# A change to a kernel

A Trainium2 kernel in raw Bass. Each change is traced through the code before it is run; then its result is given, and at the end why.

## The inputs

From the reference program:

~~~python
kernel_name = 'mk_metaformer_d1_conv_nchw384_r4_bbacc4'
~~~

The reference program's inputs, by name, type and shape:

~~~text
x: float32 [4, 96, 56, 56]
L0_conv_xl: float32 [1]
L0_conv_qkv_w: float32 [288, 96]
L0_conv_proj_w: float32 [96, 96]
L0_conv_proj_b: float32 [96]
L0_ffn_gate_w: float32 [96, 4]
L0_ffn_gate_b: float32 [4]
L0_ffn_w1: float32 [4, 96, 384]
L0_ffn_b1: float32 [4, 384]
L0_ffn_w2: float32 [4, 384, 96]
L0_ffn_b2: float32 [4, 96]
~~~

## The kernel

This version passes the check below. Parts that the changes do not touch are left out, as marked.

~~~python
from contextlib import ExitStack
import numpy as np
import concourse.bass as bass
from concourse import mybir
F32 = mybir.dt.float32
F16 = mybir.dt.float16
I32 = mybir.dt.int32
ALU = mybir.AluOpType
ACT = mybir.ActivationFunctionType
AX = mybir.AxisListType
B, C, H, W = 4, 96, 56, 56
SP = 8
G = H // SP
GP = G + 2
N = G * G
K9 = 3 * GP
PT = 2 * W
TU = SP * W // PT
UT = TU * PT
T = G * TU
IMG = H * W
TOK = B * IMG
HEADS = 8
HD = C // HEADS
HALF = 64
ZONE = 32
GROUPS = HEADS * ZONE // 128
E = 4
HID = 4 * C
CH = HID // 128
CB = C + 1
WS = 64.0
BANK = 512
NEG = -1.0e30
AW = GP * GP + GP
CE = C + E
XC = CE + 1
XR = C + G
NLOG = K9 + E
HALF_T = (0, 16, T)
SLOTS = G * E
ALL = B * SLOTS
FW = UT + 128 - PT
NTMP = 4
def constants():
# ... lines 46 to 54 left out
    table = np.concatenate([np.eye(128), centre, onehot, zone, below, rank], axis=1)
    inner = np.zeros((GP, GP))
    inner[1:-1, 1:-1] = 1.0
    row = np.concatenate([inner.reshape(-1), np.zeros(AW - GP * GP)])[None]
    cells = ((np.arange(IMG) % W) // SP)[None, :] == np.arange(G)[:, None]
# ... lines 60 to 67 stand in the diff
        def sem(name):
            return ctx.enter_context(nc.semaphore(name))
        tab = sb("tab", [128, table.shape[1]])
# ... lines 71 to 74 left out
        ident = cut(128)
# ... lines 76 to 79 left out
        zeros = sb("zeros", [PT, XC])
# ... lines 81 to 91 left out
        b2_st = sb("b2_st", [1, E * C])
        b2_hl = sb("b2_hl", [128, E * C], F16)
        b2_low = sb("b2_low", [1, E * C], F16)
        xt = sb("xt", [PT, B, T, XC])
        xch = sb("xch", [XR, IMG])
# ... lines 97 to 100 left out
        cellw = sb("cellw", [PT, T, G])
        st2 = sb("st2", [PT, T, 6])
        mom2 = sb("mom2", [PT, 5, T])
        rstd2 = sb("rstd2", [PT, T])
        mr = sb("mr", [PT, T])
# ... lines 106 to 108 left out
        sfw = sb("sfw", [XR, G, NLOG])
# ... lines 110 to 128 left out
        xs = sb("xs", [PT, T, C])
        x16 = sb("x16", [PT, T, 2, C], F16)
        xhl = sb("xhl", [CB, 2, 2, IMG], F16)
        gl = sb("gl", [PT, 2, T, E])
        gs = sb("gs", [PT, 3, T])
# ... lines 134 to 140 stand in the diff
        w1_st = stage[0:CB, 0:E * HID]
        w2_st = stage[:, E * HID:E * HID + E * CH * C]
        ps = ctx.enter_context(nc.psum_tensor("ps", [128, 8, BANK], F32))
        names = """
# ... lines 145 to 151 stand in the diff
            side_done side_act side_dve z_done hh_ready h_ready hl_ready y_done y_read sum_done
            norm1_step norm2_step attn_step gate_step weights_step""".split()
        S = {n: sem(n) for n in names}
        Y, SIDE = 6, 7
# ... lines 156 to 187 stand in the diff
            return "side_" + READER[v[1]]
        def reads_up_to(v):
            return sum(reader_of(u) == reader_of(v) for u, _ in visits[0:number[v] + 1])
# ... lines 191 to 196 stand in the diff
        def half_tiles(k):
            return HALF_T[k], HALF_T[k + 1]
        def project_rows(k):
            return (range(0, 5), range(5, G))[k]
        @block.sync
        def _(sp):
            def load_tokens(b):
                for part, t0, t1 in (("a", 0, T // 2), ("b", T // 2, T)):
                    sp.dma_start(xt[:, b, t0:t1, :], xtok[:, b, t0:t1, :]).then_inc(S[f"x{part}_in{b}"], 16)
            def load_channels(b):
# ... lines 207 to 223 stand in the diff
                                 rows_of(b, r)[:, :, 0:C]).then_inc(S["out_stored"], 16)
            sp.wait_ge(S["out_stored"], B * G * 16)
        @block.gpsimd
# ... lines 227 to 238 stand in the diff
                pool.wait_ge(S["aff_ready"], b + 1)
                pool.tensor_tensor(affr[:], aff[:], rstd1[:].unsqueeze(2).to_broadcast([PT, T, K9]), ALU.mult
                                   ).then_inc(S["affr_ready"], 1)
# ... lines 242 to 245 left out
            def tokens_low(b, r):
                pool.wait_ge(S["xs_ready"], b * G + r + 1)
                pool.wait_ge(S["xhi_ready"], b * G + r + 1)
                rows = slice(r * TU, (r + 1) * TU)
                pool.tensor_tensor(x16[:, rows, 1, :], xs[:, rows, :], x16[:, rows, 0, :], ALU.subtract
                                   ).then_inc(S["xlo_ready"], 1)
            def add_expert(i):
                b, slot = divmod(i, SLOTS)
                rows = rows_of(b, slot // E)[:, :, 0:C]
                pool.wait_ge(S["y_read"], i + 1)
                if i > 0:
# ... lines 257 to 290 stand in the diff
            def split_weights():
                act.wait_ge(S["weights_in"], 64)
                act.activation(w1_hi[:], w1_st, ACT.Copy, scale=WS).then_inc(S["w_hi"], 1)
                act.activation(w2_hi[:].rearrange("p a c -> p (a c)"), w2_st, ACT.Copy, scale=WS
                               ).then_inc(S["w_hi"], 1)
                act.activation(b2_hl[0:1, :], b2_st[:], ACT.Copy, scale=WS).then_inc(S["w_hi"], 1)
            def cells_centred(b):
                bank = opened((b, "CEN", 0))
                for i in range(3):
                    ins = act.copy(sfw[0:C, :, i * GP:(i + 1) * GP],
                                   bank[0:C, i * GP:(i + G) * GP].rearrange("p (r j) -> p r j", j=GP))
                ins.then_inc(S["side_act"], 1)
# ... lines 303 to 325 left out
            def heads_turned(b):
                bank = opened((b, "HET", 0))
                act.copy(aoT[0:C, 0:GP * GP].rearrange("p (i j) -> p i j", j=GP)[:, 1:G + 1, 1:G + 1],
                         bank[0:C, 0:N].rearrange("p (i j) -> p i j", j=G)).then_inc(S["side_act"], 1)
            def projected(b, k):
                rows = project_rows(k)
                bank = opened((b, "PRO", k))
                units = slice(rows[0], rows[-1] + 1)
                act.copy(so[0:ZONE, units, :], bank[0:ZONE, 0:len(rows) * CE].rearrange("p (n c) -> p n c", c=CE)
# ... lines 335 to 352 stand in the diff
                bank = opened((b, "TRN", r))
                if r == 0 and b >= 2:
                    act.wait_ge(S["z_done"], (b - 1) * SLOTS)
                act.copy(xhl[0:C, b % 2, :, r * UT:(r + 1) * UT],
                         bank[0:C, 0:UT].bitcast(F16).rearrange("p (h n) -> p h n", h=2)).then_inc(S["side_act"], 1)
# ... lines 358 to 360 left out
            def side_read(v):
                b, kind, k = v
                if kind == "CEN":
                    cells_centred(b)
                elif kind == "AFT":
                    affinities_turned(b, k)
                elif kind == "SUPT":
                    super_turned(b)
                elif kind == "PRT":
                    probabilities_turned(b)
                elif kind == "HET":
                    heads_turned(b)
                elif kind == "PRO":
                    projected(b, k)
                elif kind == "TRN":
                    tokens_turned(b, k)
            def hidden_high(i):
# ... lines 378 to 387 stand in the diff
                    act.wait_ge(S["weights_set"], 1)
# ... lines 389 to 395 stand in the diff
            split_weights()
            affinities_turned(0, 0)
# ... lines 398 to 401 left out
            attention_exponentials(0)
            probabilities_turned(0)
# ... lines 404 to 445 stand in the diff
                def __init__(self, name):
                    self.sem, self.n = S[name], 0
                def mark(self, ins):
                    ins.then_inc(self.sem, 1)
# ... lines 450 to 471 left out
            def variance(s, st, m, eps):
                s.mark(dve.tensor_tensor(m[:, 0, :], st[:, :, 1], st[:, :, 4], ALU.subtract))
                s.link(dve.tensor_tensor(m[:, 1, :], st[:, :, 2], st[:, :, 5], ALU.add))
                s.mark(dve.scalar_tensor_tensor(out=m[:, 2, :], in0=m[:, 0, :], scalar=0.25, in1=m[:, 0, :],
                                                op0=ALU.mult, op1=ALU.mult))
# ... lines 477 to 487 stand in the diff
            def deviation_begin(b):
                dve.wait_ge(S["affr_ready"], b)
                n1.settle()
                variance(n1, st1, mom1, 1e-6).then_inc(S["var_ready"], 1)
# ... lines 492 to 500 stand in the diff
                                  ALU.mult).then_inc(S["cell_ready"], 1)
            def cells_summed(b):
                bank = opened((b, "SF", 0))
                dve.tensor_copy(sg[:].rearrange("p (i j) -> p i j", j=GP)[:, 1:G + 1, 1:G + 1],
                                bank[0:C, 0:N].rearrange("p (i j) -> p i j", j=G)).then_inc(S["side_dve"], 1)
            def logits(b, k):
                t0, t1 = half_tiles(k)
                if b > 0 and k == 0:
                    dve.wait_ge(S["aff_hi"], 2 * b)
                    dve.wait_ge(S["aff_lo"], b)
                    dve.wait_ge(S["affr_ready"], b)
                z = opened((b, "LOG", k))[0:PT, 0:(t1 - t0) * NLOG].rearrange("p (t n) -> p t n", n=NLOG)
                n1.mark(dve.tensor_tensor(aff[:, t0:t1, :], z[:, :, 0:K9], per_token(rc[:, t0:t1], K9), ALU.mult))
                dve.tensor_copy(xt[:, b, t0:t1, C:CE], z[:, :, K9:NLOG]).then_inc(S["side_dve"], 1)
            def affinity_peaks():
                n1.settle()
                n1.mark(dve.tensor_reduce(affs[:, 0, :], aff[:], AX.X, ALU.max))
# ... lines 518 to 531 left out
                dve.tensor_tensor(affr[:], aff[:], per_token(rstd1[:], K9), ALU.mult).then_inc(S["affr_ready"], 1)
# ... lines 533 to 580 left out
            def pixel_statistics(b, r):
                dve.wait_ge(S["side_dve"], reads_up_to((b, "PIX", r)))
                for t in range(r * TU, (r + 1) * TU):
                    ins = dve.bn_stats(st2[:, t, :], xt[:, b, t, 0:C])
                n2.mark(ins)
# ... lines 586 to 589 left out
            def pixel_deviation(b):
                if b > 0:
                    dve.wait_ge(S["xs_ready"], b * G)
# ... lines 593 to 598 stand in the diff
                g = gl[:, b % 2, :, :]
                if b >= 2:
                    dve.wait_ge(S["y_read"], (b - 1) * SLOTS)
                n2.settle()
                gt.link(dve.tensor_tensor(g, xt[:, b, :, C:CE], over_experts(rstd2[:]), ALU.mult))
                gt.link(dve.tensor_tensor(g, g, gate_bb[0:PT, :].unsqueeze(1).to_broadcast([PT, T, E]), ALU.add))
                gt.link(dve.tensor_reduce(gs[:, 0, :], g, AX.X, ALU.max))
                dve.tensor_tensor(g, g, over_experts(gs[:, 0, :]), ALU.subtract).then_inc(S["gate_shifted"], 1)
            pair = gc[:].rearrange("p t (e j) -> p t e j", e=E)
            def gate_probabilities(b):
                g = gl[:, b % 2, :, :]
                dve.wait_ge(S["gate_exp"], b + 1)
                gt.link(dve.tensor_reduce(gs[:, 1, :], g, AX.X, ALU.add))
                gt.link(dve.reciprocal(gs[:, 1, :], gs[:, 1, :]))
                gt.link(dve.tensor_tensor(g, g, over_experts(gs[:, 1, :]), ALU.mult))
            def gate_pairs(b):
# ... lines 615 to 618 left out
            def gate_ranks(b):
# ... lines 620 to 622 left out
            def gate_chosen(b):
# ... lines 624 to 644 left out
            def side_read(v):
# ... lines 646 to 664 left out
            def low_part(i):
                dve.wait_ge(S["h_ready"], i + 1)
# ... lines 667 to 673 stand in the diff
                r, e = divmod(slot, E)
                dve.wait_ge(S["y_done"], i + 1)
# ... lines 676 to 679 left out
                dve.tensor_tensor(tmp[:, i % NTMP, :, :],
                                  ps[0:PT, Y, 0:TU * C].rearrange("p (t c) -> p t c", c=C),
                                  gl[:, b % 2, r * TU:(r + 1) * TU, e].unsqueeze(2).to_broadcast([PT, TU, C]),
                                  ALU.mult).then_inc(S["y_read"], 1)
            dve.memset(zeros[:], 0.0).then_inc(S["zeros_set"], 1)
            dve.memset(sg[:], 0.0).then_inc(S["zeros_set"], 1)
            dve.memset(b2_hl[:], 0.0).then_inc(S["zeros_set"], 1)
# ... lines 687 to 693 stand in the diff
            dve.tensor_copy(gate_c[:], ps[0:C, 0, 0:E]).then_inc(S["gatew_set"], 1)
            dve.wait_ge(S["gatew_set"], 1)
            dve.tensor_copy(sfw[0:C, :, K9:NLOG], gate_c[:].unsqueeze(1).to_broadcast([C, G, E])
                            ).then_inc(S["gatew_set"], 1)
            dve.wait_ge(S["gatew_done"], 2)
            dve.tensor_copy(wproj_sb[:, C:CE], ps[0:CB, 1, 0:E]).then_inc(S["gatew_set"], 1)
# ... lines 700 to 702 left out
            affinity_peaks()
            affinity_shift()
            affinity_sums(0)
# ... lines 706 to 777 stand in the diff
                u = before_in_bank(v)
# ... lines 779 to 816 stand in the diff
                o = bank((b, "AFT", k))
                for j in range(min(2, G - 2 * k) * TU):
                    ins = pe.transpose(o[0:3 * ZONE, j * PT // 2:(j + 1) * PT // 2].bitcast(F16),
                                       aff16[:, 2 * k * TU + j, :], ident16[0:PT, 0:PT])
                ins.then_inc(S["side_done"], 1)
# ... lines 822 to 837 left out
            def scores(b):
                pe.wait_ge(S["side_dve"], reads_up_to((b, "QKV", 0)))
                o = bank((b, "SCO", 0))
                for g in range(GROUPS):
                    for h in range(4):
                        ins = pe.matmul(o[g * HALF:(g + 1) * HALF, h * N:(h + 1) * N], qm[:, g, h, :], kk[:, g, :],
# ... lines 844 to 863 left out
            def project(b, k):
# ... lines 865 to 867 left out
                for n, r in enumerate(project_rows(k)):
                    ins = pe.matmul(o[0:ZONE, n * CE:(n + 1) * CE], aoT[:, r * GP:r * GP + ZONE], wproj_sb[:],
                                    start=True, stop=True)
                ins.then_inc(S["side_done"], 1)
            def pixels(b, r):
# ... lines 873 to 877 left out
                for j in range(TU):
                    c0 = r * UT + j * PT
                    ins = pe.matmul(o[0:PT, j * CE:(j + 1) * CE], affT[:, c0:c0 + PT], so[:, r, :], start=True,
                                    stop=True)
                ins.then_inc(S["side_done"], 1)
            def turn_tokens(b, r):
                pe.wait_ge(S["xhi_ready"], b * G + r + 1)
                pe.wait_ge(S["xlo_ready"], b * G + r + 1)
                o = bank((b, "TRN", r))
                for half in range(2):
                    for j in range(TU):
                        c0 = (half * UT + j * PT) // 2
# ... lines 890 to 905 stand in the diff
                    turn_super(b)
                elif kind == "SUPT":
# ... lines 908 to 924 left out
            def first_layer(i):
                b, slot = divmod(i, SLOTS)
                r, e = divmod(slot, E)
                if e == 0:
                    pe.wait_ge(S["side_act"], reads_up_to((b, "TRN", r)))
                if i >= 2:
                    pe.wait_ge(S["h_ready"], i - 1)
                for c in range(CH):
                    w0 = e * HID + c * 128
                    for n, (ww, half) in enumerate(((w1_hi, 0), (w1_hi, 1), (w1_lo, 0))):
                        ins = pe.matmul(ps[:, CH * (i % 2) + c, 0:UT], ww[:, w0:w0 + 128],
                                        xhl[:, b % 2, half, r * UT:(r + 1) * UT], start=(n == 0), stop=(n == 2))
                ins.then_inc(S["z_done"], 1)
            def second_layer(i):
# ... lines 939 to 942 left out
                pe.matmul(y, ones16[:], b2_hl[:, e * C:(e + 1) * C].unsqueeze(1).to_broadcast([128, TU, C]),
                          start=True, stop=False, skip_group_check=True)
                pe.wait_ge(S["hh_ready"], i + 1)
# ... lines 946 to 952 stand in the diff
                    for c in range(CH):
                        ins = pe.matmul(y[:, j, :], hl[:, i % 2, c, j * PT:j * PT + 128], w2_hi[:, e * CH + c, :],
                                        start=False, stop=(j == TU - 1 and c == CH - 1), skip_group_check=True)
                ins.then_inc(S["y_done"], 1)
            pe.wait_ge(S["tab_in"], 16)
            pe.wait_ge(S["gatew_in"], 32)
            pe.matmul(ps[0:C, 0, 0:E], centring, gate_st[:], start=True, stop=True).then_inc(S["gatew_done"], 1)
            pe.wait_ge(S["zeros_set"], 3)
# ... lines 961 to 986 stand in the diff
    import concourse.bacc as bacc
# ... lines 988 to 994 stand in the diff
    wqkv = np.concatenate([wqk.reshape(C, -1), wqkv[:, 2].reshape(C, C)], axis=1)
    arrays = {
        "x": lay(np.asarray(x).transpose(1, 0, 2, 3).reshape(C, TOK)),
        "xtok": lay(np.concatenate([np.asarray(x).reshape(B, C, T, PT).transpose(3, 0, 2, 1),
                                    np.zeros((PT, B, T, XC - C), np.float32)], axis=3)),
        "table": table,
# ... lines 1001 to 1006 stand in the diff
        "projx": lay(np.concatenate([np.asarray(L0_conv_proj_w), np.asarray(L0_conv_proj_b)[:, None]], axis=1)),
        "gate_w": lay(L0_ffn_gate_w),
# ... lines 1009 to 1021 left out
~~~

## The check

Each version is built for the chip and then run in the instruction-level simulator with its race detector on. The run must end, and the outputs must be finite and agree with the reference within bounds. A version can fail by a data race, a semaphore race, a deadlock, NaN or inf, wrong values, a read of memory that it has not written, or a refusal by the build. The simulator fills memory that was never written with NaN and refuses most reads of bytes that still belong to an earlier tile.

## Change 1, to the kernel above

~~~diff
--- before.py
+++ after.py
@@ -60,8 +60,10 @@
     col = np.tile(np.arange(GP), 3)
     near = np.where(np.abs(col[None] - (np.arange(G) + 1)[:, None]) <= 1, 0.0, NEG)
     near = np.tile(np.concatenate([near, np.zeros((G, E))], axis=1), (1, G))
-    return (table.astype(np.float32), row.astype(np.float32), cells.astype(np.float32), near.astype(np.float32))
-def build(nc, x, xtok, table, inner, cells, near, wqkv, wproj, bproj, projx, gate_w, gate_b, w1, b1, w2, b2, out):
+    ones = np.tile(np.concatenate([np.ones(IMG), np.zeros(IMG)]), 2)[None]
+    return (table.astype(np.float32), row.astype(np.float32), cells.astype(np.float32), near.astype(np.float32),
+            ones.astype(np.float16))
+def build(nc, x, xtok, table, inner, cells, near, ones, wqkv, wproj, bproj, projx, gate_w, gate_b, w1, b1, w2, b2, out):
     with ExitStack() as ctx:
         def sb(name, shape, dt=F32):
             return ctx.enter_context(nc.sbuf_tensor(name, shape, dt))
@@ -134,7 +136,7 @@
         gc = sb("gc", [PT, T, E * E])
         ga = sb("ga", [PT, 2, T, E])
         h32 = sb("h32", [128, 2, CH, UT])
-        hh = sb("hh", [128, 2, CH, FW], F16)
+        hh = sb("hh", [128, 3, CH, FW], F16)
         hl = sb("hl", [128, 2, CH, FW], F16)
         tmp = sb("tmp", [PT, NTMP, TU, C])
         stage = h32[:].rearrange("p i c n -> p (i c n)")
@@ -145,7 +147,7 @@
             tab_in small_in gatew_in weights_in near_in cells_in xa_in0 xa_in1 xa_in2 xa_in3
             xb_in0 xb_in1 xb_in2 xb_in3
             xch_in b2_moved out_stored
-            zeros_set pool_set ident16_set gatew_done gatew_set w_hi weights_set
+            ones_in zeros_set pool_set ident16_set gatew_done gatew_set w_hi weights_set
             var_ready rstd_ready cell_ready shifted exp_ready aff_ready affr_ready
             aff_hi aff_lo prob_ready so_hi so_mid norm_ready xs_ready xhi_ready xlo_ready
             gate_shifted gate_exp gate_ready
@@ -156,32 +158,40 @@
         READER = {"SF": "dve", "CEN": "act", "LOG": "dve", "SFT": "dve", "AFT": "act", "SUP": "dve", "SUPT": "act",
                   "QKV": "dve", "SCO": "dve", "PRT": "act", "HEA": "dve", "HET": "act", "PRO": "dve", "PIX": "dve",
                   "TRN": "act"}
-        FIRST = ([("SF", 0), ("CEN", 0), ("LOG", 0), ("LOG", 1), ("SFT", 0), ("AFT", 0), ("SUP", 0), ("AFT", 1),
-                  ("SUPT", 0), ("AFT", 2), ("QKV", 0), ("AFT", 3), ("SCO", 0), ("PRT", 0), ("HEA", 0), ("HET", 0),
-                  ("PRO", 0), ("PRO", 1)] + [("PIX", r) for r in range(G)] + [("TRN", 0)])
-        NEXT = {(0, 0): ("SF", 0), (1, 0): ("CEN", 0), (2, 0): ("LOG", 0), (2, 1): ("LOG", 1), (8, 0): ("SFT", 0),
-                (9, 0): ("SUP", 0), (9, 1): ("AFT", 0), (10, 0): ("SUPT", 0), (10, 1): ("AFT", 1),
-                (11, 0): ("QKV", 0), (11, 1): ("AFT", 2), (12, 0): ("SCO", 0), (12, 1): ("AFT", 3),
-                (14, 0): ("PRT", 0), (15, 0): ("HEA", 0), (16, 0): ("HET", 0), (17, 0): ("PRO", 0),
-                (17, 1): ("PRO", 1), (18, 1): ("PIX", 0), (19, 0): ("PIX", 1), (19, 1): ("PIX", 2),
-                (20, 0): ("PIX", 3), (20, 1): ("PIX", 4), (21, 0): ("PIX", 5), (21, 1): ("PIX", 6),
-                (26, 0): ("TRN", 0)}
-        SAME = {(0, 1): ("TRN", 1), (3, 0): ("TRN", 2), (4, 0): ("TRN", 3), (5, 0): ("TRN", 4), (13, 0): ("TRN", 5),
-                (16, 1): ("TRN", 6)}
-        assert not set(NEXT) & set(SAME)
+        BEFORE = ([(0, "SF", 0), (0, "CEN", 0), (0, "LOG", 0), (0, "LOG", 1), (0, "SFT", 0), (0, "AFT", 0),
+                   (0, "SUP", 0), (0, "AFT", 1), (0, "SUPT", 0), (0, "AFT", 2), (0, "QKV", 0), (0, "AFT", 3),
+                   (0, "SCO", 0), (0, "PRT", 0), (0, "HEA", 0), (0, "HET", 0), (0, "PRO", 0), (0, "PRO", 1)]
+                  + [(0, "PIX", r) for r in range(G)] + [(1, "SF", 0), (1, "CEN", 0), (0, "TRN", 0)])
+        BETWEEN = [(0, "TRN", 1), (1, "LOG", 0), (1, "LOG", 1)]
+        TABLE = {(0, 0): (0, "TRN", 2), (1, 0): (0, "TRN", 3), (2, 0): (0, "TRN", 4),
+                 (4, 0): (1, "SFT", 0, 0, 4), (4, 1): (1, "SFT", 0, 1, 4), (5, 0): (1, "SFT", 0, 2, 4),
+                 (5, 1): (1, "SFT", 0, 3, 4), (6, 0): (1, "SUP", 0), (6, 1): (1, "AFT", 0), (7, 0): (1, "SUPT", 0),
+                 (7, 1): (1, "AFT", 1), (8, 0): (1, "QKV", 0), (8, 1): (1, "AFT", 2), (9, 0): (1, "SCO", 0),
+                 (9, 1): (1, "AFT", 3), (10, 0): (0, "TRN", 5), (11, 0): (1, "PRT", 0), (11, 1): (0, "TRN", 6),
+                 (12, 0): (1, "HEA", 0), (13, 0): (1, "HET", 0), (14, 0): (1, "PRO", 0), (14, 1): (1, "PRO", 1),
+                 (15, 1): (1, "PIX", 0), (16, 0): (1, "PIX", 1), (17, 0): (1, "PIX", 2), (18, 0): (1, "PIX", 3),
+                 (19, 0): (1, "PIX", 4), (20, 0): (1, "PIX", 5), (20, 1): (1, "PIX", 6),
+                 (21, 0): (2, "SF", 0, 0, 4), (21, 1): (2, "SF", 0, 1, 4), (22, 0): (2, "SF", 0, 2, 4),
+                 (22, 1): (2, "SF", 0, 3, 4), (23, 0): (2, "CEN", 0), (24, 0): (1, "TRN", 0),
+                 (24, 1): (2, "LOG", 0, 0, 2), (25, 0): (2, "LOG", 0, 1, 2), (25, 1): (2, "LOG", 1, 0, 2),
+                 (26, 0): (2, "LOG", 1, 1, 2), (27, 0): (1, "TRN", 1)}
         def side_at(b, slot, half):
-            if (slot, half) in SAME:
-                return (b,) + SAME[slot, half]
-            if (slot, half) in NEXT and b + 1 < B:
-                return (b + 1,) + NEXT[slot, half]
-            return None
+            entry = TABLE.get((slot, half))
+            if entry is None or b + entry[0] >= B:
+                return None
+            part, parts = entry[3:5] or (0, 1)
+            return (b + entry[0], entry[1], entry[2]), part, parts
+        def read_at(b, slot, half):
+            entry = side_at(b, slot, half)
+            return entry[0] if entry and entry[1] == entry[2] - 1 else None
         ROTATE = (SIDE, Y, 5)
-        visits = [((0,) + v, ROTATE[n % 3]) for n, v in enumerate(FIRST)]
+        visits = [(v, ROTATE[n % 3]) for n, v in enumerate(BEFORE)]
+        visits += [(v, ROTATE[n % 2]) for n, v in enumerate(BETWEEN)]
         for b in range(B):
             for slot in range(SLOTS):
                 for half in range(2):
-                    if side_at(b, slot, half):
-                        visits.append((side_at(b, slot, half), SIDE))
+                    if read_at(b, slot, half):
+                        visits.append((read_at(b, slot, half), SIDE))
         number = {v: n for n, (v, _) in enumerate(visits)}
         bank_of = {v: bank for v, bank in visits}
         def reader_of(v):
@@ -191,6 +201,8 @@
         def before_in_bank(v):
             same = [u for u, bank in visits[0:number[v]] if bank == bank_of[v]]
             return same[-1] if same else None
+        def last_before_slots(bank):
+            return [u for u, where in visits[0:len(BEFORE)] if where == bank][-1]
         block = ctx.enter_context(nc.Block())
         def rows_of(b, r):
             return xt[:, b, r * TU:(r + 1) * TU, :]
@@ -207,17 +219,20 @@
                 sp.dma_start(xch[0:C, :], x[:, b * IMG:(b + 1) * IMG]).then_inc(S["xch_in"], 16)
             load_tokens(0)
             load_channels(0)
+            sp.wait_ge(S["xch_in"], 16)
             load_tokens(1)
             sp.wait_ge(S["pool_set"], 3)
             sp.dma_start(aoT[C:CB, :], inner).then_inc(S["near_in"], 16)
+            sp.wait_ge(S["side_done"], number[(0, "LOG", 1)] + 1)
+            load_channels(1)
             load_tokens(2)
             load_tokens(3)
             sp.wait_ge(S["weights_set"], 1)
             sp.dma_start(b2_hl[1:2, :], b2_low[:]).then_inc(S["b2_moved"], 16)
             for b in range(B):
-                if b + 1 < B:
-                    sp.wait_ge(S["side_done"], number[(b, "LOG", 1)] + 1)
-                    load_channels(b + 1)
+                if b + 2 < B:
+                    sp.wait_ge(S["side_done"], number[(b + 1, "LOG", 1)] + 1)
+                    load_channels(b + 2)
                 for r in range(G):
                     sp.wait_ge(S["sum_done"], b * SLOTS + (r + 1) * E)
                     sp.dma_start(out[b * IMG + r * UT:b * IMG + (r + 1) * UT, :].rearrange("(t p) c -> p t c", p=PT),
@@ -227,12 +242,11 @@
         def _(pool):
             for n, (what, value) in enumerate((
                     (minus_half[:], -0.5), (aff16[:], 0.0), (aoT[:], 0.0), (vT[:], 1.0), (qm[:], 0.0), (ones16[:], 1.0),
-                    (hh[:, :, :, UT:FW], 0.0), (hl[:, :, :, UT:FW], 0.0), (xhl[C:CB, :, 0, :], 1.0),
-                    (xhl[C:CB, :, 1, :], 0.0))):
+                    (hh[:, :, :, UT:FW], 0.0), (hl[:, :, :, UT:FW], 0.0))):
                 pool.memset(what, value).then_inc(S["pool_set"], 1)
                 pool.wait_ge(S["pool_set"], n + 1)
             def deviation(b):
-                pool.wait_ge(S["var_ready"], b)
+                pool.wait_ge(S["var_ready"], b - 1)
                 pool.tensor_tensor(rstd1[:], mom1[:, 3, :], minus_half[:].to_broadcast([PT, T]), ALU.pow
                                    ).then_inc(S["rstd_ready"], 1)
             def affinities_scaled(b):
@@ -257,34 +271,34 @@
                     pool.wait_ge(S["sum_done"], i)
                 pool.tensor_tensor(rows, rows, tmp[:, i % NTMP, :, :], ALU.add).then_inc(S["sum_done"], 1)
             affinities_low(0)
-            deviation(1)
             for r in range(G):
                 tokens_low(0, r)
             for i in range(ALL):
                 b, slot = divmod(i, SLOTS)
                 add_expert(i)
                 if b + 1 < B:
-                    if slot == 6:
+                    if slot == 2:
                         affinities_scaled(b + 1)
-                    if slot == 7:
+                    if slot == 4:
                         affinities_low(b + 1)
-                    if slot in (24, 25, 26):
-                        for r in range(2 * (slot - 24), 2 * (slot - 24) + 2):
-                            tokens_low(b + 1, r)
+                    if 22 <= slot <= 27:
+                        tokens_low(b + 1, slot - 22)
                     if slot == 27:
                         tokens_low(b + 1, G - 1)
-                if b + 2 < B and slot == 16:
+                if b + 2 < B and slot == 14:
                     deviation(b + 2)
         @block.scalar
         def _(act):
             for dst, src, name in (
                     (tab[:], table, "tab_in"), (gate_st[:], gate_w, "gatew_in"), (projx_sb[:], projx, "gatew_in"),
+                    (sfw[C:XR, :, :].rearrange("p r n -> p (r n)"), near, "cells_in"), (xch[C:XR, :], cells, "cells_in"),
                     (wproj_sb[0:C, 0:C], wproj, "small_in"), (wproj_sb[C:CB, 0:C], bproj, "small_in"),
                     (wqkv_sb[:], wqkv, "small_in"), (gate_bb[:], gate_b.to_broadcast([128, E]), "small_in"),
-                    (sfw[C:XR, :, :].rearrange("p r n -> p (r n)"), near, "near_in"), (xch[C:XR, :], cells, "cells_in"),
-                    (w1_st[0:C, :], w1, "weights_in"), (w1_st[C:CB, :], b1, "weights_in"), (w2_st, w2, "weights_in"),
-                    (b2_st[:], b2, "weights_in")):
+                    (xhl[C:CB, :, :, :].rearrange("p i h n -> p (i h n)"), ones, "ones_in")):
                 act.dma_start(dst, src).then_inc(S[name], 16)
+            act.wait_ge(S["xch_in"], 16)
+            for dst, src in ((w1_st[0:C, :], w1), (w1_st[C:CB, :], b1), (w2_st, w2), (b2_st[:], b2)):
+                act.dma_start(dst, src).then_inc(S["weights_in"], 16)
             def opened(v):
                 act.wait_ge(S["side_done"], number[v] + 1)
                 return ps[:, bank_of[v], :]
@@ -335,18 +349,11 @@
                          ).then_inc(S["so_hi"], 1)
                 act.wait_ge(S["so_hi"], 2 * b + k + 1)
                 act.copy(so[ZONE:2 * ZONE, units, :], so[0:ZONE, units, :]).then_inc(S["so_mid"], 1)
-            def normalise(b, r):
-                if r == 0:
-                    act.wait_ge(S["norm_ready"], b + 1)
-                    if b > 0:
-                        act.wait_ge(S["xlo_ready"], b * G)
-                        act.wait_ge(S["side_done"], number[(b - 1, "TRN", G - 1)] + 1)
-                for t in range(r * TU, (r + 1) * TU):
-                    ins = act.activation(xs[:, t, :], xt[:, b, t, 0:C], ACT.Identity, bias=mr[:, t:t + 1],
-                                         scale=rstd2[:, t:t + 1])
-                ins.then_inc(S["xs_ready"], 1)
             def tokens_high(b, r):
                 act.wait_ge(S["xs_ready"], b * G + r + 1)
+                if r == 0 and b > 0:
+                    act.wait_ge(S["xlo_ready"], b * G)
+                    act.wait_ge(S["side_done"], number[(b - 1, "TRN", G - 1)] + 1)
                 rows = slice(r * TU, (r + 1) * TU)
                 act.copy(x16[:, rows, 0, :], xs[:, rows, :]).then_inc(S["xhi_ready"], 1)
             def tokens_turned(b, r):
@@ -378,10 +385,10 @@
                 z = ps[:, CH * (i % 2):CH * (i % 2) + CH, 0:UT]
                 act.wait_ge(S["z_done"], i + 1)
                 if i == 0:
-                    act.wait_ge(S["pool_set"], 10)
-                if i >= 2:
-                    act.wait_ge(S["y_done"], i - 1)
-                act.activation(hh[:, i % 2, :, 0:UT], z, ACT.Gelu, scale=1.0 / WS).then_inc(S["hh_ready"], 1)
+                    act.wait_ge(S["pool_set"], 8)
+                if i >= 3:
+                    act.wait_ge(S["y_done"], i - 2)
+                act.activation(hh[:, i % 3, :, 0:UT], z, ACT.Gelu, scale=1.0 / WS).then_inc(S["hh_ready"], 1)
             def hidden_full(i):
                 z = ps[:, CH * (i % 2):CH * (i % 2) + CH, 0:UT]
                 if i < 2:
@@ -389,7 +396,7 @@
                 else:
                     act.wait_ge(S["hl_ready"], i - 1)
                 act.activation(h32[:, i % 2, :, :], z, ACT.Gelu, scale=1.0 / WS).then_inc(S["h_ready"], 1)
-            act.wait_ge(S["pool_set"], 10)
+            act.wait_ge(S["pool_set"], 8)
             cells_centred(0)
             affinity_exponentials(0)
             affinities_high(0)
@@ -404,42 +411,39 @@
             heads_turned(0)
             projected(0, 0)
             projected(0, 1)
-            normalise(0, 0)
             tokens_high(0, 0)
+            tokens_high(0, 1)
             gate_exponentials(0)
+            cells_centred(1)
             tokens_turned(0, 0)
-            for r in range(1, G):
-                normalise(0, r)
-                tokens_high(0, r)
             hidden_high(0)
             hidden_full(0)
+            tokens_turned(0, 1)
+            for r in range(2, G):
+                tokens_high(0, r)
+            hidden_high(1)
+            hidden_full(1)
             for i in range(ALL):
                 b, slot = divmod(i, SLOTS)
-                first, second = side_at(b, slot, 0), side_at(b, slot, 1)
-                if first:
-                    side_read(first)
-                if i + 1 < ALL:
-                    hidden_high(i + 1)
-                if second:
-                    side_read(second)
-                if i + 1 < ALL:
-                    hidden_full(i + 1)
+                for half in range(2):
+                    if read_at(b, slot, half):
+                        side_read(read_at(b, slot, half))
+                if i + 2 < ALL:
+                    hidden_high(i + 2)
+                    hidden_full(i + 2)
                 if b + 1 < B:
-                    if slot == 4:
+                    if slot == 0:
                         affinity_exponentials(b + 1)
-                    if slot == 6:
+                    if slot == 3:
                         affinities_high(b + 1)
-                    if slot == 12:
+                    if slot == 10:
                         attention_exponentials(b + 1)
-                    if slot in (23, 24, 25):
-                        for r in range(2 * (slot - 23), 2 * (slot - 23) + 2):
-                            normalise(b + 1, r)
-                            tokens_high(b + 1, r)
-                    if slot == 24:
+                    if 22 <= slot <= 27:
+                        tokens_high(b + 1, slot - 22)
+                    if slot == 27:
+                        tokens_high(b + 1, G - 1)
+                    if slot == 23:
                         gate_exponentials(b + 1)
-                    if slot == 26:
-                        normalise(b + 1, G - 1)
-                        tokens_high(b + 1, G - 1)
         @block.vector
         def _(dve):
             class Steps:
@@ -477,11 +481,15 @@
                 s.link(dve.tensor_scalar(m[:, 1, :], m[:, 1, :], 1.0 / C, eps, ALU.mult, ALU.add))
                 return dve.tensor_tensor(m[:, 3, :], m[:, 2, :], m[:, 1, :], ALU.add)
             def statistics(b, t0, t1):
-                dve.wait_ge(S[f"x{'a' if t1 <= T // 2 else 'b'}_in{b}"], 16)
+                for part, first, last in (("a", 0, T // 2), ("b", T // 2, T)):
+                    if t0 < last and t1 > first:
+                        dve.wait_ge(S[f"x{part}_in{b}"], 16)
                 for t in range(t0, t1):
                     ins = dve.bn_stats(st1[:, t, :], xt[:, b, t, 0:C])
                 n1.mark(ins)
-            def deviation_first():
+            def deviation_first(b):
+                if b > 0:
+                    dve.wait_ge(S["affr_ready"], b)
                 n1.settle()
                 n1.link(variance(n1, st1, mom1, 1e-6))
                 newton(n1, rstd1[:], mom1[:, 3, :])
@@ -492,9 +500,9 @@
             def cell_weights(b):
                 if b == 0:
                     dve.wait_ge(S["tab_in"], 16)
-                else:
-                    dve.wait_ge(S["rstd_ready"], b)
-                    dve.wait_ge(S["var_ready"], b)
+                elif b > 1:
+                    dve.wait_ge(S["rstd_ready"], b - 1)
+                    dve.wait_ge(S["var_ready"], b - 1)
                 n1.mark(dve.tensor_tensor(xt[:, b, :, CE], mom1[:, 3, :], rstd1[:], ALU.mult))
                 n1.link(dve.tensor_scalar(rc[:], rstd1[:], float(C) ** -0.5 / (SP * SP), None, ALU.mult))
                 dve.tensor_tensor(cellw[:], per_token(rstd1[:], G), onehot.unsqueeze(1).to_broadcast([PT, T, G]),
@@ -593,6 +601,16 @@
                 newton(n2, rstd2[:], mom2[:, 3, :])
                 dve.scalar_tensor_tensor(out=mr[:], in0=mom2[:, 4, :], scalar=-0.5, in1=rstd2[:], op0=ALU.mult,
                                          op1=ALU.mult).then_inc(S["norm_ready"], 1)
+            def normalise(b, r):
+                if r == 0:
+                    dve.wait_ge(S["norm_ready"], b + 1)
+                    if b > 0:
+                        dve.wait_ge(S["xhi_ready"], b * G)
+                        dve.wait_ge(S["xlo_ready"], b * G)
+                for t in range(r * TU, (r + 1) * TU):
+                    ins = dve.tensor_scalar(xs[:, t, :], xt[:, b, t, 0:C], rstd2[:, t:t + 1], mr[:, t:t + 1], ALU.mult,
+                                            ALU.add)
+                ins.then_inc(S["xs_ready"], 1)
             def over_experts(v):
                 return per_token(v, E)
             def gate_logits(b):
@@ -667,7 +685,7 @@
                 dve.wait_ge(S["hh_ready"], i + 1)
                 if i >= 2:
                     dve.wait_ge(S["y_done"], i - 1)
-                dve.tensor_tensor(hl[:, i % 2, :, 0:UT], h32[:, i % 2, :, :], hh[:, i % 2, :, 0:UT], ALU.subtract
+                dve.tensor_tensor(hl[:, i % 2, :, 0:UT], h32[:, i % 2, :, :], hh[:, i % 3, :, 0:UT], ALU.subtract
                                   ).then_inc(S["hl_ready"], 1)
             def weigh(i):
                 b, slot = divmod(i, SLOTS)
@@ -687,7 +705,7 @@
             dve.wait_ge(S["zeros_set"], 3)
             statistics(0, 0, T // 2)
             statistics(0, T // 2, T)
-            deviation_first()
+            deviation_first(0)
             cell_weights(0)
             dve.tensor_copy(ident16[:], ident).then_inc(S["ident16_set"], 1)
             dve.wait_ge(S["gatew_done"], 1)
@@ -706,72 +724,91 @@
             affinity_weights()
             affinities_scaled_first()
             split_weights()
+            statistics(1, 0, T // 2)
             super_tokens(0)
             super_normalised(0)
-            dve.wait_ge(S["pool_set"], 10)
+            dve.wait_ge(S["pool_set"], 8)
             queries(0)
-            statistics(1, 0, 7)
+            statistics(1, T // 2, 21)
             shift_scores(0)
-            statistics(1, 7, 14)
+            statistics(1, 21, T)
             finish_heads(0)
-            statistics(1, 14, 21)
-            statistics(1, 21, T)
-            deviation_begin(1)
+            deviation_first(1)
             projected(0, 0)
             projected(0, 1)
+            cell_weights(1)
             for r in range(G):
                 add_pixels(0, r)
                 pixel_statistics(0, r)
             pixel_variance(0)
             pixel_deviation(0)
-            dve.wait_ge(S["norm_ready"], 1)
+            normalise(0, 0)
+            normalise(0, 1)
             dve.wait_ge(S["small_in"], 64)
             gate_logits(0)
-            for step in (gate_probabilities, gate_pairs, gate_ranks, gate_chosen, gate_weights):
+            cells_summed(1)
+            gate_probabilities(0)
+            for r in range(2, G):
+                normalise(0, r)
+            for step in (gate_pairs, gate_ranks, gate_chosen, gate_weights):
                 step(0)
-            cell_weights(1)
             low_part(0)
+            logits(1, 0)
+            logits(1, 1)
+            affinity_peaks()
             for i in range(ALL):
                 b, slot = divmod(i, SLOTS)
-                for half in range(2):
-                    if side_at(b, slot, half) and READER[side_at(b, slot, half)[1]] == "dve":
-                        side_read(side_at(b, slot, half))
+                first, second = read_at(b, slot, 0), read_at(b, slot, 1)
+                if first and READER[first[1]] == "dve":
+                    side_read(first)
+                if i + 1 < ALL:
+                    low_part(i + 1)
+                if second and READER[second[1]] == "dve":
+                    side_read(second)
                 if b + 1 < B:
-                    if slot == 3:
-                        affinity_peaks()
-                    if slot == 4:
+                    if slot == 0:
                         affinity_shift()
-                    if slot == 5:
+                    if slot == 1:
                         affinity_sums(b + 1)
-                    if slot == 6:
+                    if slot == 2:
                         affinity_weights()
-                    if slot in (19, 20, 21):
-                        for r in range(2 * (slot - 19), 2 * (slot - 19) + 2):
-                            pixel_statistics(b + 1, r)
-                    if slot == 22:
-                        pixel_statistics(b + 1, G - 1)
+                    if 16 <= slot <= 20:
+                        pixel_statistics(b + 1, slot - 16)
+                    if slot == 20:
+                        pixel_statistics(b + 1, 5)
+                    if slot == 21:
+                        pixel_statistics(b + 1, 6)
                         pixel_variance(b + 1)
                         pixel_deviation(b + 1)
+                        normalise(b + 1, 0)
+                    if slot == 22:
+                        normalise(b + 1, 1)
+                        normalise(b + 1, 2)
+                        gate_logits(b + 1)
                     if slot == 23:
-                        gate_logits(b + 1)
+                        normalise(b + 1, 3)
+                    if slot == 24:
+                        gate_probabilities(b + 1)
+                        normalise(b + 1, 4)
                     if slot == 25:
-                        gate_probabilities(b + 1)
                         gate_pairs(b + 1)
+                        normalise(b + 1, 5)
                     if slot == 26:
                         gate_ranks(b + 1)
+                        normalise(b + 1, 6)
+                    if slot == 27:
                         gate_chosen(b + 1)
-                    if slot == 27:
                         gate_weights(b + 1)
                 if b + 2 < B:
-                    if 9 <= slot <= 15 and slot % 2 == 1:
-                        statistics(b + 2, 7 * (slot // 2 - 4), 7 * (slot // 2 - 3))
-                    if slot == 16:
+                    if 7 <= slot <= 13:
+                        statistics(b + 2, 4 * (slot - 7), 4 * (slot - 6))
+                    if slot == 14:
                         deviation_begin(b + 2)
-                    if slot == 24:
+                    if slot == 19:
                         cell_weights(b + 2)
+                    if slot == 27:
+                        affinity_peaks()
                 weigh(i)
-                if i + 1 < ALL:
-                    low_part(i + 1)
         @block.tensor
         def _(pe):
             def bank(v):
@@ -779,38 +816,53 @@
                 if u is not None:
                     pe.wait_ge(S[reader_of(u)], reads_up_to(u))
                 return ps[:, bank_of[v], :]
-            def sum_cells(b):
-                pe.wait_ge(S["cell_ready"], b + 1)
-                o = bank((b, "SF", 0))
-                for r in range(G):
-                    for j in range(TU):
-                        ins = pe.matmul(o[0:C, r * G:(r + 1) * G], xt[:, b, r * TU + j, 0:C], cellw[:, r * TU + j, :],
-                                        start=(j == 0), stop=(j == TU - 1))
-                ins.then_inc(S["side_done"], 1)
+            def share(n, part, parts):
+                return range(n * part // parts, n * (part + 1) // parts)
+            def sum_cells(b, part, parts):
+                v = (b, "SF", 0)
+                if part == 0:
+                    pe.wait_ge(S["cell_ready"], b + 1)
+                    bank(v)
+                o = ps[:, bank_of[v], :]
+                for t in share(T, part, parts):
+                    r, j = divmod(t, TU)
+                    ins = pe.matmul(o[0:C, r * G:(r + 1) * G], xt[:, b, t, 0:C], cellw[:, t, :], start=(j == 0),
+                                    stop=(j == TU - 1))
+                if part == parts - 1:
+                    ins.then_inc(S["side_done"], 1)
             def centre_cells(b):
                 pe.wait_ge(S["side_dve"], reads_up_to((b, "SF", 0)))
                 o = bank((b, "CEN", 0))
                 pe.matmul(o[0:C, 0:GP * GP], centring, sg[:], start=True, stop=True).then_inc(S["side_done"], 1)
-            def logits(b, k):
+            def logits(b, k, part, parts):
+                v = (b, "LOG", k)
                 t0, t1 = half_tiles(k)
-                if k == 0:
-                    pe.wait_ge(S["side_act"], reads_up_to((b, "CEN", 0)))
-                    pe.wait_ge(S["xch_in"], 16 * (b + 1))
-                o = bank((b, "LOG", k))
-                for t in range(t0, t1):
-                    ins = pe.matmul(o[0:PT, (t - t0) * NLOG:(t - t0 + 1) * NLOG], xch[:, t * PT:(t + 1) * PT],
-                                    sfw[:, t // TU, :], start=True, stop=True)
-                ins.then_inc(S["side_done"], 1)
-            def sum_super(b):
-                pe.wait_ge(S["affr_ready"], b + 1)
-                o = bank((b, "SFT", 0))
-                pe.matmul(o[0:XC, 0:GP * GP], zeros[:], ident[0:PT, 0:GP * GP], start=True, stop=False,
-                          skip_group_check=True)
-                for t in range(T):
+                if part == 0:
+                    if k == 0:
+                        pe.wait_ge(S["side_act"], reads_up_to((b, "CEN", 0)))
+                        pe.wait_ge(S["xch_in"], 16 * (b + 1))
+                    bank(v)
+                o = ps[:, bank_of[v], :]
+                for n in share(t1 - t0, part, parts):
+                    t = t0 + n
+                    ins = pe.matmul(o[0:PT, n * NLOG:(n + 1) * NLOG], xch[:, t * PT:(t + 1) * PT], sfw[:, t // TU, :],
+                                    start=True, stop=True)
+                if part == parts - 1:
+                    ins.then_inc(S["side_done"], 1)
+            def sum_super(b, part, parts):
+                v = (b, "SFT", 0)
+                if part == 0:
+                    pe.wait_ge(S["affr_ready"], b + 1)
+                    o = bank(v)
+                    pe.matmul(o[0:XC, 0:GP * GP], zeros[:], ident[0:PT, 0:GP * GP], start=True, stop=False,
+                              skip_group_check=True)
+                o = ps[:, bank_of[v], :]
+                for t in share(T, part, parts):
                     c0 = t // TU * GP
                     ins = pe.matmul(o[0:XC, c0:c0 + K9], xt[:, b, t, :], affr[:, t, :], start=False,
                                     stop=(t == T - 1), skip_group_check=True)
-                ins.then_inc(S["side_done"], 1)
+                if part == parts - 1:
+                    ins.then_inc(S["side_done"], 1)
             def turn_affinities(b, k):
                 pe.wait_ge(S["aff_hi"], 2 * b + 2)
                 pe.wait_ge(S["aff_lo"], b + 1)
@@ -890,16 +942,16 @@
                         ins = pe.transpose(o[0:C, c0:c0 + PT // 2].bitcast(F16), x16[:, r * TU + j, half, :],
                                            ident16[0:PT, 0:PT])
                 ins.then_inc(S["side_done"], 1)
-            def side(v):
+            def side(v, part=0, parts=1):
                 b, kind, k = v
                 if kind == "SF":
-                    sum_cells(b)
+                    sum_cells(b, part, parts)
                 elif kind == "CEN":
                     centre_cells(b)
                 elif kind == "LOG":
-                    logits(b, k)
+                    logits(b, k, part, parts)
                 elif kind == "SFT":
-                    sum_super(b)
+                    sum_super(b, part, parts)
                 elif kind == "AFT":
                     turn_affinities(b, k)
                 elif kind == "SUP":
@@ -946,7 +998,7 @@
                 for j in range(TU):
                     for c in range(CH):
                         for ww in (w2_hi, w2_lo):
-                            pe.matmul(y[:, j, :], hh[:, i % 2, c, j * PT:j * PT + 128], ww[:, e * CH + c, :],
+                            pe.matmul(y[:, j, :], hh[:, i % 3, c, j * PT:j * PT + 128], ww[:, e * CH + c, :],
                                       start=False, stop=False, skip_group_check=True)
                 pe.wait_ge(S["hl_ready"], i + 1)
                 for j in range(TU):
@@ -961,26 +1013,35 @@
             pe.wait_ge(S["gatew_set"], 1)
             pe.matmul(ps[0:CB, 1, 0:E], projx_sb[:], gate_c[:], start=True, stop=True
                       ).then_inc(S["gatew_done"], 1)
+            side(BEFORE[0])
+            side(BEFORE[1])
             pe.wait_ge(S["gatew_set"], 3)
-            pe.wait_ge(S["near_in"], 32)
-            pe.wait_ge(S["cells_in"], 16)
-            pe.wait_ge(S["small_in"], 64)
-            pe.wait_ge(S["pool_set"], 10)
+            pe.wait_ge(S["cells_in"], 32)
+            pe.wait_ge(S["pool_set"], 8)
             pe.wait_ge(S["ident16_set"], 1)
-            for v in FIRST:
-                side((0,) + v)
+            for v in BEFORE[2:]:
+                if v == (0, "QKV", 0):
+                    pe.wait_ge(S["near_in"], 16)
+                    pe.wait_ge(S["small_in"], 64)
+                side(v)
             pe.wait_ge(S["weights_set"], 1)
             pe.wait_ge(S["b2_moved"], 16)
+            pe.wait_ge(S["ones_in"], 16)
             first_layer(0)
-            pe.wait_ge(S["side_dve"], reads_up_to((0, "PIX", G - 1)))
+            pe.wait_ge(S[reader_of(last_before_slots(5))], reads_up_to(last_before_slots(5)))
+            first_layer(1)
+            for v in BETWEEN:
+                side(v)
+            for v in [u for u in BETWEEN if bank_of[u] == Y]:
+                pe.wait_ge(S[reader_of(v)], reads_up_to(v))
             for i in range(ALL):
                 b, slot = divmod(i, SLOTS)
                 if side_at(b, slot, 0):
-                    side(side_at(b, slot, 0))
-                if i + 1 < ALL:
-                    first_layer(i + 1)
+                    side(*side_at(b, slot, 0))
+                if i + 2 < ALL:
+                    first_layer(i + 2)
                 if side_at(b, slot, 1):
-                    side(side_at(b, slot, 1))
+                    side(*side_at(b, slot, 1))
                 second_layer(i)
 def kernel(x, L0_conv_xl, L0_conv_qkv_w, L0_conv_proj_w, L0_conv_proj_b, L0_ffn_gate_w, L0_ffn_gate_b, L0_ffn_w1,
            L0_ffn_b1, L0_ffn_w2, L0_ffn_b2):
@@ -988,7 +1049,7 @@
     from concourse.bass_utils import run_bass_kernel_spmd
     def lay(a):
         return np.ascontiguousarray(np.asarray(a))
-    table, inner, cells, near = constants()
+    table, inner, cells, near, ones = constants()
     wqkv = np.asarray(L0_conv_qkv_w).reshape(HEADS, 3, HD, C).transpose(3, 1, 0, 2)
     wqk = np.zeros((C, 2, HEADS, ZONE), np.float32)
     wqk[:, :, :, 0:HD] = wqkv[:, 0:2]
@@ -1001,6 +1062,7 @@
         "inner": inner,
         "cells": cells,
         "near": near,
+        "ones": ones,
         "wqkv": lay(wqkv),
         "wproj": lay(np.asarray(L0_conv_proj_w).T),
         "bproj": lay(L0_conv_proj_b).reshape(1, C),
~~~

### Trace

1. Hunks in order.
- `constants`/`build`: new f16 input `ones`, [1, 4·3136].
- `hh` grows from 2 to 3 buffers; new semaphore `ones_in`.
- Schedule: `FIRST/NEXT/SAME` become `BEFORE/BETWEEN/TABLE`, with some visits cut into parts; `visits`, `before_in_bank` and banks 5, 6, 7 follow.
- SP: `load_channels` runs a batch earlier, on `xch_in`.
- Pool: two `xhl` memsets removed, so `pool_set` ends at 8; `deviation` waits `var_ready` at b-1; slots move.
- ACT: DMAs reordered, `near` now counts on `cells_in`; `normalise` leaves; hidden layers run two slots ahead.
- DVE: gains `normalise`; batch 1 uses `deviation_first`.
- PE: `share` parts, `first_layer(i + 2)`, new prologue.
- Host: `ones` is passed after `near`.

2. `ones` replaces two memsets. The row is ones(IMG), zeros(IMG), twice; the destination order is (i h n), so half 0 gets 1 and half 1 gets 0 in both buffers, the old values. Source and `xhl` are f16, so no cast is asked of the ACT queue; the Trainium skill allows casts only from GpSimd. The tensor declarations are left out. PE waits `ones_in` 16 before `first_layer(0)`, the first reader of partition 96. ACT's `tokens_turned` writes only 0:C. Closed.

3. Input counts. `cells_in` has two DMAs, and PE waits 32 before LOG. `near_in` has only `inner`, waited at 16 before QKV. `small_in` has four (wproj, bproj, wqkv, gate_b), waited at 64. `gatew_in` has two, 32. `weights_in` has four, 64. Pool's list now has eight entries and each shown wait says 8; SP's wait for 3 still means `aoT`. CEN(0) runs before `cells_in` but reads only `centring` and `sg`, under `tab_in` and `zeros_set` 3.

4. Can `xch_in` be met by the wrong DMA? `load_channels(1)` is issued after `side_done` ≥ number[(0,LOG,1)]+1 = 4, and PE needed `xch_in` 16 for that, so load 0 has landed. ACT's and SP's waits for 16 have only load 0 able to supply the first 16. Load 2 follows LOG(1,1), load 3 follows LOG(2,1). One load is in flight at a time, and no xch row is overwritten under a logits read.

5. Banks before the slots. `BEFORE` has 18+7+3 = 28 visits. PIX6 (n=24) is in 6, SF(1) (25) in 7, CEN(1) (26) in 5, TRN(0,0) (27) in 6. `first_layer(0)` writes banks 0–2, whose gate results were read under `gatew_set` 3. `first_layer(1)` writes 3–5 after waiting for `last_before_slots(5)`, which is CEN(1) on `side_act`. BETWEEN: TRN1 in 6 waits for TRN0, LOG0(1) in 7 waits for SF(1), LOG1(1) in 6 waits for TRN1. Does `second_layer(0)` write bank 7 under LOG0's read? The loop over `bank_of[u] == Y` waits for that read. Closed.

6. Reader order against `visits`. DVE: ..., PIX6, `cells_summed(1)`, `logits(1,0)`, `logits(1,1)`. ACT: HET, `cells_centred(1)`, TRN0, TRN1. Both match, so `reads_up_to` counts the right reads. In the slots `read_at` yields a visit only at its last part, and PE increments `side_done` only then. No other SIDE visit falls between SF parts (21,0–22,1), SFT parts (4,0–5,1) or LOG parts (24,1–26,0). Slot 0's TRN2 waits for LOG1(1).

7. Split accumulation. SF parts are 7 tiles; the cut at t=7 falls inside r=1, with start at t=4 and stop at t=7. Between parts PE writes other banks only. The Trainium skill's PSUM page says `first_mm` clears its own bank's bits, so the open group survives. SFT zeroes in part 0 and then uses start=False. LOG has 16·31 = 496 columns, cut 8/8, then 6/6. Closed.

8. Two-ahead pipeline. `first_layer(2)` waits `h_ready` 1, so `hidden_full(0)` has read banks 0–2. `hidden_high(3)` reuses `hh[0]` after `y_done` 1; `second_layer(0)` by then read both halves, and its `hl_ready` wait covers `low_part(0)`. `hidden_full(2)` waits `hl_ready` 1, protecting `h32[0]`. `low_part(2)` waits `y_done` 1 for `hl[0]`. At middle i=50: PE needs `hidden_full(50)`, issued in ACT trip 48; ACT `hidden_high(52)` needs `first_layer(52)` and `y_done` 50; DVE `low_part(51)` needs `hidden_full(51)` from ACT trip 49. No cycle. Last trips: i+2<112 stops at 111; `low_part(111)` runs in trip 110. The pads of all three `hh` buffers are memset.

9. Is TRN ready for each row? `first_layer` for slot 8 runs in trip 6 (TRN2 at 0), slot 20 in trip 18 (TRN5 at 10), slot 24 in trip 22 (TRN6 at 11), next batch in trip 26 (TRN0 at 24), and its slot 4 in trip 2 (TRN1 at 27). The `xhl` reuse wait, z_done ≥ (b-1)·28, is long met.

10. `normalise` moved to DVE. Its `tensor_scalar` has two fp32 [P,1] scalars, legal. `norm_ready` is awaited, so the same-engine read of `mr` is fenced; the Trainium skill warns that DRAIN does not do this. `xs` reuse waits `xhi_ready` and `xlo_ready` b·G, covering both readers. `tokens_high` took over the `xlo_ready` and TRN waits that guard `x16`; Pool's low half follows `xhi_ready`. Batch 1: rows made in DVE slots 21,22,22,23,24,25,26 meet ACT at 22,23,24,25,26,27,27, then Pool. `add_expert` for the batch comes after `weigh`, issued after every normalise on DVE.

11. Batch-1 statistics. `statistics(1, 14, 21)` selects only part b; a later `statistics(b+2, 12, 16)` waits for both parts. `deviation_first(1)` waits `affr_ready` 1 before rewriting `mom1` and `rstd1`. Then `deviation_begin(2)` gives `var_ready` 1, `deviation(2)` waits b-1 = 1, and `cell_weights(2)` waits 1 and 1. For b=3 all are 2. `rc` is read in `logits(1,0)` after `cells_summed(1)`, whose `side_done` depended on `cell_ready` 2, which follows the `rc` write.

12. Affinity order. `affinity_peaks` for batch 1 runs before the loop, later ones at slot 27 after LOG reads at 25 and 26; shift, sums, weights are slots 0, 1, 2. Pool scales after `add_expert(2)`, which needs only `weigh(2)`; PE's SFT at slot 4 waits `affr_ready`. AFT at (6,1) follows high and low at 3 and 4. Attention: SCO at 9, exponentials at 10, PRT at 11. Prologue: `gate_exponentials(0)` precedes `cells_centred(1)` on ACT, and `gate_logits(0)` precedes `cells_summed(1)` on DVE; no loop. PRO at slot 14: ACT reads first, then DVE, and PRO1 waits for DVE. Several helper bodies here are left out.

13. SBUF growth is 3·464·2 = 2784 bytes per partition; the total cannot be formed.

14. Nothing found fails. The riskiest new access is `hh[:, i % 3]` overwritten two slots ahead, closed by `act.wait_ge(S["y_done"], i - 2)`; next is bank 7, closed by the wait over BETWEEN. Remaining doubt lies in unprinted helpers and the SBUF total. The forecast is a pass.

Verdict before the run: it passes the check (chance of passing: 83 in 100).

### Result

The version passed the check. It also gave the right result on a Trainium2 chip.

## Why change 1 passed

A near version deadlocked:

~~~text
DeadlockException: Deadlock detected!
simulate(): machine quiescent with 40 timeline(s) still parked — deadlock:
  core 0 I-1931: parked on SemWait { wait: SyncWait { sync_type: semaphore, id: 135, ant_name: Some("so_hi"), wait_mode: sem_ge_imm, wait_value: Some(3), wait_reg: None }, receive_overhead_ns: 11 }
  core 0 I-216: parked on SemWait { wait: SyncWait { sync_type: semaphore, id: 152, ant_name: Some("y_read"), wait_mode: sem_ge_imm, wait_value: Some(15), wait_reg: None }, receive_overhead_ns: 8 }
[cut]
~~~

From that version to this one:

~~~diff
--- before.py
+++ after.py
@@ -427,5 +427,5 @@
                 b, slot = divmod(i, SLOTS)
                 for half in range(2):
-                    if read_at(b, slot, half) and READER[read_at(b, slot, half)[1]] == "act":
+                    if read_at(b, slot, half):
                         side_read(read_at(b, slot, half))
                 if i + 2 < ALL:
~~~

The rule comes from the code: a visit has one `READER`, which releases its bank, but more than one engine may have work on it. `READER` gives `"PRO": "dve"`. The scalar queue's `side_read` also has `elif kind == "PRO": projected(b, k)`, whose `act.copy` into `so` increments `so_hi`. So the scalar loop must let the `PRO` visits through, as `if read_at(b, slot, half):` does. For kinds that it does not handle, its printed `side_read` has no branch, so the extra calls are harmless.

The near version added `READER[read_at(b, slot, half)[1]] == "act"`. Batch 0 still worked, since its two `projected` calls stand before the loop and bring `so_hi` to 2. At `(14, 0): (1, "PRO", 0)` the scalar queue skipped the visit, and the third increment never came. The message shows `so_hi` awaited at 3. The waiter is likely the vector queue's `projected(1, 0)`, whose body is left out; the scalar queue's own wait for 3 stands inside the skipped call. Vector then never reached `weigh(14)`, so Pool's `add_expert(14)` stayed parked on `y_read` 15, as the message says.

The trace in hindsight. The forecast was right. Step 12 came nearest, with "ACT reads first, then DVE", but did not quote the unfiltered test or set it against `READER`. Step 5 is false at "PIX6 (n=24) is in 6, SF(1) (25) in 7" and "TRN(0,0) (27) in 6": `Y, SIDE = 6, 7` and `ROTATE = (SIDE, Y, 5)` give 7, 6 and 7. TRN1 and LOG1 of `BETWEEN` are likewise in 7 and LOG0 in 6, so `second_layer(0)` writes bank 6. Step 14 repeats it with "next is bank 7"; the value is 6. The guarding waits still hold. Steps 2, 12 and 13 left unprinted declarations, helper bodies or the SBUF total open; the pass settles them for the check, and the chip run gave the right result.

To carry over. When a loop dispatches visits through a table with one reader per visit, check every engine's `side_read` for kinds that it also serves, and for semaphores incremented there, before taking the reader as the only engine with work.
